# A change to a kernel

A Trainium2 kernel in Tile for eight cores. Each change is traced through the code before it is run; then its result is given, and at the end why.

## The inputs

From the reference program:

~~~python
kernel_name = 'mk_metaformer_d1_conv_nchw256_r4_a75ec5'
_drawn_inputs = setup_float32
def setup_float32(seed: int=0):
    np.random.seed(seed)
    _w = jnp.asarray
    def _rec_inputs():
        import jax
        import jax.numpy as jnp
        _gk = jax.random.key(0)
        x = 7.22e-05 + 1 * jax.random.normal(jax.random.fold_in(_gk, 1), (8, 64, 16, 16), jnp.float32)
        return x
    x = _rec_inputs()
    def _L0_conv_setup():
        import jax, jax.numpy as jnp
        import numpy as np
        key = jax.random.key(0)
        ks = jax.random.split(key, 7)
        B, C, H, W = (8, 64, 16, 16)
        Ck, Cv, Co = (32, 32, 64)
        s = lambda fan_in: 1.0 / np.sqrt(fan_in)
        return {'x': jax.random.normal(ks[0], (B, C, H, W), dtype=jnp.float32), 'w_kq': jax.random.normal(ks[1], (Ck, C), dtype=jnp.float32) * s(C), 'b_kq': jax.random.normal(ks[2], (Ck,), dtype=jnp.float32) * s(C), 'w_v': jax.random.normal(ks[3], (Cv, C), dtype=jnp.float32) * s(C), 'b_v': jax.random.normal(ks[4], (Cv,), dtype=jnp.float32) * s(C), 'w_o': jax.random.normal(ks[5], (Co, Cv), dtype=jnp.float32) * s(Cv), 'b_o': jax.random.normal(ks[6], (Co,), dtype=jnp.float32) * s(Cv)}
    _L0_conv_all = _L0_conv_setup()
    _L0_conv_in = {k: v for k, v in _L0_conv_all.items() if k in ('w_kq', 'b_kq', 'w_v', 'b_v', 'w_o', 'b_o')}
    del _L0_conv_all
    def _L0_ffn_setup():
        import jax, jax.numpy as jnp
        import numpy as np
        N_EXPERTS = 8
        TOP_K = 2
        key = jax.random.key(0)
        ks = jax.random.split(key, 5)
        B, T, C, E, H = (8, 512, 64, 8, 682)
        scale = 1.0 / np.sqrt(C)
        return {'x': jax.random.normal(ks[0], (B, T, C), dtype=jnp.float32), 'router_w': jax.random.normal(ks[1], (E, C), dtype=jnp.float32) * scale, 'w1': jax.random.normal(ks[2], (E, H, C), dtype=jnp.float32) * scale, 'w2': jax.random.normal(ks[3], (E, C, H), dtype=jnp.float32) * (1.0 / np.sqrt(H)), 'w3': jax.random.normal(ks[4], (E, H, C), dtype=jnp.float32) * scale}
    _L0_ffn_all = _L0_ffn_setup()
    _L0_ffn_in = {k: v for k, v in _L0_ffn_all.items() if k in ('router_w', 'w1', 'w2', 'w3')}
    del _L0_ffn_all
    return {'x': x, 'L0_conv_w_kq': _L0_conv_in['w_kq'], 'L0_conv_b_kq': _L0_conv_in['b_kq'], 'L0_conv_w_v': _L0_conv_in['w_v'], 'L0_conv_b_v': _L0_conv_in['b_v'], 'L0_conv_w_o': _L0_conv_in['w_o'], 'L0_conv_b_o': _L0_conv_in['b_o'], 'L0_ffn_router_w': _L0_ffn_in['router_w'], 'L0_ffn_w1': _L0_ffn_in['w1'], 'L0_ffn_w2': _L0_ffn_in['w2'], 'L0_ffn_w3': _L0_ffn_in['w3']}
def setup_float32(seed=0):
    import zlib
    import numpy as np
    out = dict(_drawn_inputs(seed))
    spreads = {}
    factors = {'L0_conv_b_kq': 4.796}
    for name, (base, spread) in spreads.items():
        noise = np.random.default_rng([zlib.crc32(name.encode()), seed]).standard_normal(out[name].shape)
        drawn = base * np.exp(spread * noise) if base else spread * noise
        out[name] = jnp.asarray(drawn.astype(out[name].dtype))
    for name, factor in factors.items():
        out[name] = (out[name] * factor).astype(out[name].dtype)
    return out
def setup_inputs():
    return {k: jnp.asarray(v).astype(jnp.bfloat16) for k, v in setup_float32(0).items()}
~~~

## The kernel

This version passes the check below.

~~~python
from concourse import mybir
F32 = mybir.dt.float32
BF = mybir.dt.bfloat16
ACT = mybir.ActivationFunctionType
OP = mybir.AluOpType
AX = mybir.AxisListType
ENG = mybir.EngineType
NE = 8
NM = 5
MAIN = 640
REM = 42
BASE0 = 0
CORES = ("core_a", "core_b", "hbm")
def input_shard_spec():
    return {
        "x": (CORES, None, None, None),
        "L0_ffn_w1": (CORES, None, None),
        "L0_ffn_w2": (CORES, None, None),
        "L0_ffn_w3": (CORES, None, None),
    }
def kernel(tc, ins, outs):
    nc = tc.nc
    ins = {k: v[tuple(slice(None) for _ in v.shape)] for k, v in ins.items()}
    out = outs[0][:, :, :, :]
    with tc.sbuf_pool(name="sb", bufs=1) as sb:
        wall = [
            sb.tile([128, NE, 384], BF, name="w13a"),
            sb.tile([128, NE, 320], BF, name="w13b"),
            sb.tile([128, NE, 384], BF, name="w2all"),
        ]
        every = sb.tile([64, NE, 256], BF, name="every")
        with tc.collective(
            replica_groups=[list(range(8))], shared_outs=[w[:] for w in wall] + [every[:]], sems=4
        ) as cc:
            with tc.manual_schedule(engines={ENG.PE, ENG.Activation, ENG.DVE, ENG.SP, ENG.Pool}):
                _body(tc, nc, sb, ins, out, cc, wall, every)
CAP = 128
def _body(tc, nc, sb, ins, out, cc, wall, every):
    x = ins["x"].rearrange("b c h w -> (b c) (h w)")
    w1, w3, w2 = (ins["L0_ffn_" + k].rearrange("e r c -> (e r) c") for k in ("w1", "w3", "w2"))
    def bcast(k, dst, src):
        inc = cc.remote_dma_broadcast_einops(dst[:], src, remote_sem=cc.sems[k], repeat="R p f -> S p R f")
        cc.wait_inc(cc.sems[k], inc, acquire=[dst[:]])
    def T(shape, dtype, name):
        return sb.tile(shape, dtype, name=name)
    xs = T([64, 256], BF, "xs")
    wkq = T([32, 64], BF, "wkq")
    wv = T([32, 64], BF, "wv")
    wo = T([64, 32], BF, "wo")
    bkq = T([32, 1], BF, "bkq")
    bv = T([32, 1], BF, "bv")
    bo = T([1, 64], BF, "bo")
    rw = T([8, 64], BF, "rw")
    w13n = [T([128, NM * 64], BF, f"wn{s}") for s in range(2)]
    w13r = [T([64, 64], BF, f"wr{s}") for s in range(2)]
    n2 = T([64, 704], BF, "n2")
    ones2 = T([128, 256], BF, "ones2")
    nc.vector.memset(ones2[:], 1.0)
    for s in range(2):
        nc.vector.memset(w13r[s][:], 0.0)
    nc.vector.memset(n2[:, 682:704], 0.0)
    nc.sync.dma_start(out=xs[:], in_=x)
    nc.scalar.dma_start(out=wkq[:], in_=ins["L0_conv_w_kq"])
    for s, w in enumerate((w1, w3)):
        nc.sync.dma_start(out=w13n[s][:], in_=w[0:MAIN].rearrange("(p m) c -> p (m c)", p=128))
    for s, w in enumerate((w1, w3)):
        nc.sync.dma_start(out=w13r[s][0:REM, :], in_=w[MAIN:682])
    nc.sync.dma_start(out=n2[:, 0:682], in_=w2)
    nc.sync.dma_start(out=rw[:], in_=ins["L0_ffn_router_w"])
    nc.sync.dma_start(out=bo[:], in_=ins["L0_conv_b_o"].unsqueeze(0))
    ident = T([128, 128], BF, "ident")
    nc.gpsimd.affine_select(
        out=ident[:], in_=ones2[:, 0:128], pattern=[[-1, 128]], compare_op=OP.is_equal, fill=0.0, base=0, channel_multiplier=1
    )
    nc.gpsimd.dma_start(out=bkq[:], in_=ins["L0_conv_b_kq"].unsqueeze(1))
    nc.gpsimd.dma_start(out=wo[:], in_=ins["L0_conv_w_o"])
    nc.gpsimd.dma_start(out=wv[:], in_=ins["L0_conv_w_v"])
    nc.gpsimd.dma_start(out=bv[:], in_=ins["L0_conv_b_v"].unsqueeze(1))
    tri = T([128, 128], BF, "tri")
    nc.gpsimd.affine_select(
        out=tri[:], in_=ones2[:, 0:128], pattern=[[1, 128]], compare_op=OP.is_ge, fill=0.0, base=0, channel_multiplier=-1
    )
    slot = T([128, 2 * CAP], BF, "slot")
    nc.gpsimd.iota(slot[:], pattern=[[1, 2 * CAP]], base=1, channel_multiplier=0, allow_small_or_imprecise_dtypes=True)
    w2r = T([128, NE, 64], BF, "w2r")
    nc.gpsimd.memset(w2r[:], 0.0)
    nc.scalar.preload_act_table_set("natural_log_exp_and_others")
    mean64 = T([64, 32], BF, "mean64")
    nc.vector.memset(mean64[:], 1.0 / 64)
    eps6 = T([128, 1], F32, "eps6")
    nc.vector.memset(eps6[:], 1e-6)
    eps5 = T([128, 1], F32, "eps5")
    nc.vector.memset(eps5[:], 1e-5)
    ones = T([1, 128], BF, "ones")
    nc.vector.memset(ones[:], 1.0)
    cen = T([64, 128], BF, "cen")
    for h in range(2):
        nc.vector.tensor_scalar(cen[:, 64 * h : 64 * h + 64], ident[0:64, 0:64], -1.0 / 64, None, op0=OP.add)
    wloc = [T([128, 384], BF, "l0"), T([128, 320], BF, "l1"), T([128, 384], BF, "l2")]
    with tc.psum_pool(name="ps1", bufs=1) as ps1:
        def pa(shape, dtype=F32):
            return ps1.tile(shape, dtype, name="pa", tag="a", bufs=7)
        p_warm = ps1.tile([128, 256], F32, name="p_warm", tag="w", bufs=1)
        def warm(n):
            for _ in range(n):
                nc.tensor.matmul(p_warm[:], lhsT=ident[:], rhs=ones2[:])
        p_xc = pa([64, 256])
        nc.tensor.matmul(p_xc[:], lhsT=cen[:, 0:64], rhs=xs[:])
        p_xc2 = pa([64, 256])
        nc.tensor.matmul(p_xc2[:], lhsT=cen[:, 0:64], rhs=xs[:])
        sq = T([64, 256], BF, "sq")
        nc.scalar.activation(sq[:], p_xc[:], ACT.Square)
        xc = T([64, 256], BF, "xc")
        nc.vector.tensor_copy(xc[:], p_xc2[:])
        p_w = pa([64, 32], BF)
        nc.tensor.transpose(p_w[:, 0:32], wkq[:], ident[0:32, 0:32])
        wkqT = T([64, 32], BF, "wkqT")
        nc.vector.tensor_copy(wkqT[:], p_w[:, 0:32])
        p_var = pa([32, 256])
        nc.tensor.matmul(p_var[:], lhsT=mean64[:], rhs=sq[:])
        p_kq = pa([32, 256])
        nc.tensor.matmul(p_kq[:], lhsT=wkqT[:], rhs=xc[:])
        p_vT = pa([128, 2])
        for i in range(2):
            nc.tensor.matmul(p_vT[:, i : i + 1], lhsT=sq[:, 128 * i : 128 * i + 128], rhs=mean64[:, 0:1])
        lr = T([32, 256], F32, "lr")
        nc.scalar.activation(lr[:], p_var[:], ACT.Ln, bias=eps6[0:32, :])
        r = T([32, 256], F32, "r")
        nc.scalar.activation(r[:], lr[:], ACT.Exp, scale=-0.5)
        lrT = T([128, 2], F32, "lrT")
        nc.scalar.activation(lrT[:], p_vT[:], ACT.Ln, bias=eps6[:])
        rT = T([128, 2], F32, "rT")
        nc.scalar.activation(rT[:], lrT[:], ACT.Exp, scale=-0.5)
        bkq32 = T([32, 1], F32, "bkq32")
        nc.vector.tensor_copy(bkq32[:], bkq[:])
        p_w13 = pa([128, 704], BF)
        for s in range(2):
            o = slice(64 * s, 64 * s + 64)
            for m in range(NM):
                nc.tensor.transpose(p_w13[o, 128 * m : 128 * m + 128], w13n[s][:, 64 * m : 64 * m + 64], ident[:])
        nc.scalar.copy(wloc[0][:], p_w13[:, 0:384])
        bcast(0, wall[0], wloc[0][:])
        p_sm = pa([128, 256], BF)
        nc.tensor.transpose(p_sm[0:32, 0:64], wo[:], ident[0:64, 0:64])
        for i in range(2):
            nc.tensor.transpose(p_sm[:, 128 + 64 * i : 192 + 64 * i], xs[:, 128 * i : 128 * i + 128], ident[0:64, 0:64])
        woT = T([32, 64], BF, "woT")
        nc.scalar.copy(woT[:], p_sm[0:32, 0:64])
        t0 = T([32, 256], BF, "t0")
        nc.vector.tensor_tensor(t0[:], p_kq[:], r[:], op=OP.mult)
        tb = T([32, 256], BF, "tb")
        nc.vector.tensor_scalar(tb[:], t0[:], bkq32[:], None, op0=OP.add)
        p_s = [pa([128, 256]) for _ in range(2)]
        for i in range(2):
            nc.tensor.matmul(p_s[i][:], lhsT=tb[:, 128 * i : 128 * i + 128], rhs=t0[:])
        p_v = pa([128, 136])
        nc.tensor.matmul(p_v[0:64, 0:64], lhsT=wv[:], rhs=woT[:])
        wvoT = T([64, 64], BF, "wvoT")
        nc.scalar.copy(wvoT[:], p_v[0:64, 0:64])
        nc.tensor.transpose(p_sm[0:64, 64:72], rw[:], ident[0:8, 0:8])
        bvb = T([32, 128], BF, "bvb")
        nc.vector.tensor_copy(bvb[:], bv[:].to_broadcast([32, 128]))
        nmx = T([128, 2], F32, "nmx")
        for i in range(2):
            nc.vector.tensor_reduce(nmx[:, i : i + 1], p_s[i][:], axis=AX.X, op=OP.max, negate=True)
        zz = T([128, 2], F32, "zz")
        rz = T([128, 2], F32, "rz")
        et = T([128, 2, 256], BF, "et")
        eT = T([128, 2, 256], BF, "eT")
        for i in range(2):
            nc.scalar.activation(
                et[:, i, :], p_s[i][:], ACT.Exp, bias=nmx[:, i : i + 1], accum_out=zz[:, i : i + 1]
            )
        rw0 = T([64, 8], BF, "rw0")
        nc.vector.tensor_copy(rw0[:], p_sm[0:64, 64:72])
        for s in range(2):
            o = slice(64 * s, 64 * s + 64)
            nc.tensor.transpose(p_w13[o, 640:704], w13r[s][:], ident[0:64, 0:64])
        nc.scalar.copy(wloc[1][:], p_w13[:, 384:704])
        bcast(1, wall[1], wloc[1][:])
        p_vv = pa([128, 2, 64])
        for i in range(2):
            nc.tensor.matmul(p_vv[:, i, :], lhsT=xc[:, 128 * i : 128 * i + 128], rhs=wvoT[:])
        nc.tensor.matmul(p_v[:, 64:128], lhsT=bvb[:], rhs=woT[:], start=True, stop=False)
        nc.tensor.matmul(p_v[:, 64:128], lhsT=ones[:], rhs=bo[:], start=False, stop=True)
        nc.tensor.matmul(p_v[:, 128:136], lhsT=cen[:], rhs=rw0[:])
        vT = T([128, 2, 64], BF, "vT")
        for i in range(2):
            nc.vector.tensor_scalar(vT[:, i, :], p_vv[:, i, :], rT[:, i : i + 1], None, op0=OP.mult)
        t32 = T([128, 2, 64], F32, "t32")
        p_eT = []
        for i in range(2):
            p = pa([128, 2, 128], BF)
            p_eT.append(p)
            for j in range(2):
                nc.tensor.transpose(p[:, j, :], et[:, i, 128 * j : 128 * j + 128], ident[:])
            nc.vector.tensor_copy(eT[:, i, :], p[:].rearrange("p a b -> p (a b)"))
            nc.vector.reciprocal(rz[:, i : i + 1], zz[:, i : i + 1])
        rwT = T([128, 2, 8], BF, "rwT")
        nc.vector.tensor_copy(rwT[:, 0, :], p_v[:, 128:136])
        bb = T([128, 64], F32, "bb")
        nc.vector.tensor_copy(bb[:], p_v[:, 64:128])
        xTb = T([128, 2, 64], F32, "xTb")
        nc.vector.tensor_tensor(
            xTb[:],
            p_sm[:, 128:256].rearrange("p (a c) -> p a c", a=2),
            bb[:].unsqueeze(1).to_broadcast([128, 2, 64]),
            op=OP.add,
        )
        nc.vector.tensor_tensor(rwT[:, 1, :], p_v[:, 128:136], rwT[:, 0, :], op=OP.subtract)
        p_o = []
        for i in range(2):
            p = pa([128, 64])
            p_o.append(p)
            for j in range(2):
                nc.tensor.matmul(
                    p[:], lhsT=eT[:, i, 128 * j : 128 * j + 128], rhs=vT[:, j, :], start=(j == 0), stop=(j == 1)
                )
        for i in range(2):
            nc.vector.scalar_tensor_tensor(
                t32[:, i, :], p_o[i][:], rz[:, i : i + 1], xTb[:, i, :], op0=OP.mult, op1=OP.add
            )
        p_w2 = pa([128, 384], BF)
        for m in range(NM):
            nc.tensor.transpose(p_w2[:, 64 * m : 64 * m + 64], n2[:, m:MAIN:NM], ident[0:64, 0:64])
        for h in range(2):
            nc.tensor.transpose(p_w2[64 * h : 64 * h + 64, 320:384], n2[:, MAIN:704], ident[0:64, 0:64])
        warm(2)
        td = T([128, 2, 2, 64], BF, "td")
        nc.scalar.copy(td[:, :, 0, :], t32[:])
        st = T([128, 2, 6], F32, "st")
        mv = T([128, 2, 2], F32, "mv")
        for i in range(2):
            nc.vector.bn_stats(st[:, i, :], t32[:, i, :])
        nc.vector.tensor_tensor(td[:, :, 1, :], t32[:], td[:, :, 0, :], op=OP.subtract)
        for i in range(2):
            nc.vector.bn_aggr(mv[:, i, :], st[:, i, :])
        p_t = pa([128, 2, 128], BF)
        for i in range(2):
            nc.tensor.transpose(p_t[:, i, :], td[:, i, :, :], ident[:])
        warm(2)
        lr2 = T([128, 2], F32, "lr2")
        nc.scalar.activation(lr2[:], mv[:, :, 1], ACT.Ln, bias=eps5[:])
        rs = T([128, 2], F32, "rs")
        nc.scalar.activation(rs[:], lr2[:], ACT.Exp, scale=-0.5)
        nc.scalar.copy(wloc[2][:], p_w2[:])
        bcast(2, wall[2], wloc[2][:])
        nc.scalar.preload_act_table_set("silu_and_others")
        hlT = T([128, 256], BF, "hlT")
        nc.vector.tensor_copy(hlT[:], p_t[:].rearrange("p a b -> p (a b)"))
        p_l = pa([128, 2, 8])
        for i in range(2):
            for j in range(2):
                nc.tensor.matmul(
                    p_l[:, i, :], lhsT=hlT[:, 128 * i : 128 * i + 128], rhs=rwT[:, j, :], start=(j == 0), stop=(j == 1)
                )
        warm(4)
        tn = T([128, 2, 2, 64], BF, "tn")
        for i in range(2):
            nc.vector.tensor_scalar(
                tn[:, i],
                t32[:, i, :].unsqueeze(1).to_broadcast([128, 2, 64]),
                mv[:, i, 0:1],
                rs[:, i : i + 1],
                op0=OP.subtract,
                op1=OP.mult,
            )
        top = T([128, 2, 8], F32, "top")
        for i in range(2):
            nc.vector.max(top[:, i, :], p_l[:, i, :])
        msk = T([128, 2, 8], BF, "msk")
        nc.vector.tensor_tensor(msk[:], p_l[:], top[:, :, 1:2].to_broadcast([128, 2, 8]), op=OP.is_ge)
        p_c = pa([128, 2, 8])
        nc.tensor.matmul(p_c[:, 0, :], lhsT=tri[:], rhs=msk[:, 0, :])
        nc.tensor.matmul(p_c[:, 1, :], lhsT=tri[:], rhs=msk[:, 1, :], start=True, stop=False)
        nc.tensor.matmul(p_c[:, 1, :], lhsT=ones2[:, 0:128], rhs=msk[:, 0, :], start=False, stop=True)
        p_n = pa([1, 8])
        for i in range(2):
            nc.tensor.matmul(p_n[:], lhsT=ones2[:, 0:1], rhs=msk[:, i, :], start=(i == 0), stop=(i == 1))
        warm(4)
        d = T([128, 2, 8], F32, "d")
        for i in range(2):
            nc.vector.tensor_scalar(
                d[:, i, :], p_l[:, i, :], top[:, i, 0:1], rs[:, i : i + 1], op0=OP.subtract, op1=OP.mult
            )
        th = T([128, 2, 8], F32, "th")
        nc.scalar.activation(th[:], d[:], ACT.Tanh, scale=0.5)
        rank = T([128, 2, 8], F32, "rank")
        nc.vector.tensor_tensor(rank[:], p_c[:], msk[:], op=OP.mult)
        cnt = T([1, 1], mybir.dt.int32, "cnt")
        nc.vector.tensor_reduce(cnt[:], p_n[:], axis=AX.X, op=OP.max)
        P = T([128, 2, NE, CAP], BF, "P")
        def onehot(eng, e, base):
            for i in range(2):
                eng.tensor_scalar(
                    P[:, i, e, :], slot[:, base : base + CAP], rank[:, i, e : e + 1], None, op0=OP.is_equal
                )
        for e in range(6):
            onehot(nc.vector, e, BASE0)
        for e in range(6, 8):
            onehot(nc.gpsimd, e, BASE0)
        den = T([128, 2, 8], F32, "den")
        nc.vector.tensor_scalar(den[:], th[:], -1.0, 1.0, op0=OP.mult, op1=OP.add)
        nc.vector.reciprocal(den[:], den[:])
        ee = T([128, 2, 2, 8], F32, "ee")
        nc.vector.scalar_tensor_tensor(ee[:, 0], th[:], 1.0, den[:], op0=OP.add, op1=OP.mult)
        nc.vector.tensor_tensor(ee[:, 1], ee[:, 0], msk[:], op=OP.mult)
        sums = T([128, 2, 2], F32, "sums")
        nc.vector.tensor_reduce(sums[:], ee[:], axis=AX.X, op=OP.add)
        S = T([128, 2], F32, "S")
        nc.vector.scalar_tensor_tensor(S[:], sums[:, 0], 1e-9, sums[:, 1], op0=OP.mult, op1=OP.add)
        nc.vector.reciprocal(S[:], S[:])
        g = T([128, 2, 8], BF, "g")
        nc.vector.tensor_tensor(g[:], ee[:, 1], S[:].unsqueeze(2).to_broadcast([128, 2, 8]), op=OP.mult)
    for h in range(2):
        o = slice(64 * h, 64 * h + 64)
        nc.gpsimd.tensor_copy(w2r[o, h::2, :], wall[2][o, h::2, 320:384])
    def wcol(e, m):
        return wall[0][:, e, 128 * m : 128 * m + 128] if m < 3 else wall[1][:, e, 128 * (m - 3) : 128 * m - 256]
    units = []
    for q in range(4):
        for e in (2 * q, 2 * q + 1):
            for m in range(NM):
                units.append([(e, wcol(e, m), slice(0, 128), wall[2][:, e, 64 * m : 64 * m + 64], m)])
        units.append(
            [(e, wall[1][:, e, 256:320], slice(64 * (e % 2), 64 * (e % 2) + 64), w2r[:, e, :], NM) for e in (2 * q, 2 * q + 1)]
        )
    NG = 11
    gs = T([128, NE], F32, "gs")
    PT = T([128, NE, 256], BF, "PT")
    X = T([128, NE, CAP], BF, "X")
    hs = T([128, 44, CAP], BF, "hs")
    hm = T([128, 44, CAP], BF, "hm")
    ys = T([128, NE, 64], BF, "ys")
    BUFS = {"h1": 2, "m": 3, "y": 2, "o": 1}
    with tc.psum_pool(name="ps2", bufs=1, reuse_waits="tile") as ps2:
        def gather(q, tag, copy):
            pX = ps2.tile([128, 2, CAP], F32, name="pX", tag=tag, bufs=BUFS[tag])
            for i in range(2):
                nc.tensor.matmul(
                    pX[:], lhsT=tn[:, i], rhs=P[:, i, 2 * q : 2 * q + 2, :], start=(i == 0), stop=(i == 1)
                )
            copy(X[:, 2 * q : 2 * q + 2, :], pX[:])
        def spread(q, copy):
            pT = ps2.tile([128, 2, 2, 128], BF, name="pT", tag="m", bufs=3)
            for e in range(2):
                for i in range(2):
                    nc.tensor.transpose(pT[:, e, i, :], P[:, i, 2 * q + e, :], ident[:])
            copy(PT[:, 2 * q : 2 * q + 2, :], pT[:].rearrange("p a b c -> p a (b c)"))
        def slot_gates():
            pg = ps2.tile([128, NE], F32, name="pg", tag="m", bufs=3)
            for e in range(NE):
                for i in range(2):
                    nc.tensor.matmul(
                        pg[:, e : e + 1], lhsT=P[:, i, e, :], rhs=g[:, i, e : e + 1], start=(i == 0), stop=(i == 1)
                    )
            nc.scalar.copy(gs[:], pg[:])
        def hidden(k):
            p1 = ps2.tile([128, 4, CAP], F32, name="p1", tag="h1", bufs=2)
            p3 = ps2.tile([128, 4, CAP], F32, name="p3", tag="m", bufs=3)
            for a in range(4):
                for e, w, cols, w2s, m in units[4 * k + a]:
                    nc.tensor.matmul(p1[cols, a, :], lhsT=w[0:64], rhs=X[0:64, e, :])
                    nc.tensor.matmul(p3[cols, a, :], lhsT=w[64:128], rhs=X[64:128, e, :])
            u = slice(4 * k, 4 * k + 4)
            nc.scalar.activation(hs[:, u, :], p1[:], ACT.Silu)
            nc.vector.tensor_tensor(hm[:, u, :], p3[:], hs[:, u, :], op=OP.mult)
        pye = {}
        def ymm(k):
            for u in range(4 * k, 4 * k + 4):
                q, j = divmod(u, 11)
                if j == 0:
                    pye[q] = ps2.tile([128, 2, 64], F32, name="p_ye", tag="y", bufs=2)
                for e, w, cols, w2s, m in units[u]:
                    nc.tensor.matmul(
                        pye[q][:, e % 2, :], lhsT=hm[:, u, :], rhs=w2s,
                        start=(j == 0), stop=(m == NM and e % 2 == 1),
                    )
                if j == 10:
                    for e in (2 * q, 2 * q + 1):
                        nc.scalar.mul(ys[:, e, :], pye[q][:, e % 2, :], gs[:, e : e + 1])
        def overflow():
            for e in range(NE):
                onehot(nc.vector, e, CAP - BASE0)
            slot_gates()
            for q in range(4):
                gather(q, "m", nc.vector.tensor_copy)
                spread(q, nc.vector.tensor_copy)
            for k in range(NG):
                hidden(k)
                ymm(k)
            p_f = ps2.tile([128, 2, 64], F32, name="p_f", tag="h1", bufs=2)
            for i in range(2):
                for e in range(NE):
                    nc.tensor.matmul(
                        p_f[:, i, :], lhsT=PT[:, e, 128 * i : 128 * i + 128], rhs=ys[:, e, :],
                        start=(e == 0), stop=(e == NE - 1),
                    )
            nc.vector.tensor_tensor(t32[:], t32[:], p_f[:], op=OP.add)
            nc.vector.tensor_copy(td[:, :, 0, :], t32[:])
            nc.vector.tensor_tensor(td[:, :, 1, :], t32[:], td[:, :, 0, :], op=OP.subtract)
        def combine(q):
            for e in (2 * q, 2 * q + 1):
                nc.tensor.matmul(p_y[0][:], lhsT=ys[:, e, :], rhs=PT[:, e, :], start=False, stop=(e == NE - 1))
        p_y = [None]
        for q, tag in enumerate(("y", "y", "o", "h1")[0:2]):
            gather(q, tag, nc.scalar.copy)
        for k in range(NG):
            hidden(k)
            if k == 0:
                gather(2, "o", nc.scalar.copy)
                gather(3, "y", nc.scalar.copy)
            if k == 1:
                slot_gates()
            if k >= 2:
                ymm(k - 2)
            if k in (2, 4, 6, 8):
                spread(k // 2 - 1, nc.scalar.copy)
            if k == 3:
                p_y[0] = ps2.tile([64, 256], F32, name="p_y", tag="o", bufs=1)
                for j in range(2):
                    for i in range(2):
                        nc.tensor.matmul(
                            p_y[0][:, 128 * i : 128 * i + 128], lhsT=td[:, i, j, :], rhs=ident[:],
                            start=(i == 0 and j == 0), stop=False,
                        )
            if k in (5, 8):
                combine((k - 5) // 3)
        ymm(NG - 2)
        combine(2)
        ymm(NG - 1)
        combine(3)
        p_y = p_y[0]
        yo = T([64, 256], BF, "yo")
        nc.vector.tensor_copy(yo[:], p_y[:])
    bcast(3, every, yo[:])
    o4 = out.rearrange("r c h w -> c r (h w)")
    for i, eng in enumerate((nc.sync, nc.scalar)):
        eng.dma_start(out=o4[32 * i : 32 * i + 32], in_=every[32 * i : 32 * i + 32, :, :])
~~~

## The check

Each version is built for the chip and then run in the instruction-level simulator with its race detector on. The run must end, and the outputs must be finite and agree with the reference within bounds. A version can fail by a data race, a semaphore race, a deadlock, NaN or inf, wrong values, a read of memory that it has not written, or a refusal by the build. The simulator fills memory that was never written with NaN and refuses most reads of bytes that still belong to an earlier tile. Tile gives a tile its slot at its first write; tiles of one tag take their slots in the order in which the code first writes them, while other ready work may be reordered; a deadlock over slots is found when the kernel is built.

## Change 1, to the kernel above

~~~diff
--- before.py
+++ after.py
@@ -289,16 +289,27 @@
         nc.vector.tensor_tensor(rank[:], p_c[:], msk[:], op=OP.mult)
         cnt = T([1, 1], mybir.dt.int32, "cnt")
         nc.vector.tensor_reduce(cnt[:], p_n[:], axis=AX.X, op=OP.max)
-        P = T([128, 2, NE, CAP], BF, "P")
-        def onehot(eng, e, base):
+        class Pass:
+            def __init__(self, name, base):
+                self.base = base
+                self.P = T([128, 2, NE, CAP], BF, name + "P")
+                self.gs = T([128, NE], F32, name + "gs")
+                self.PT = T([128, NE, 256], BF, name + "PT")
+                self.X = T([128, NE, CAP], BF, name + "X")
+                self.hs = T([128, 44, CAP], BF, name + "hs")
+                self.hm = T([128, 44, CAP], BF, name + "hm")
+                self.ys = T([128, NE, 64], BF, name + "ys")
+                self.pye = {}
+        one, two = Pass("a", BASE0), Pass("b", CAP - BASE0)
+        def onehot(z, eng, e):
             for i in range(2):
                 eng.tensor_scalar(
-                    P[:, i, e, :], slot[:, base : base + CAP], rank[:, i, e : e + 1], None, op0=OP.is_equal
+                    z.P[:, i, e, :], slot[:, z.base : z.base + CAP], rank[:, i, e : e + 1], None, op0=OP.is_equal
                 )
         for e in range(6):
-            onehot(nc.vector, e, BASE0)
+            onehot(one, nc.vector, e)
         for e in range(6, 8):
-            onehot(nc.gpsimd, e, BASE0)
+            onehot(one, nc.gpsimd, e)
         den = T([128, 2, 8], F32, "den")
         nc.vector.tensor_scalar(den[:], th[:], -1.0, 1.0, op0=OP.mult, op1=OP.add)
         nc.vector.reciprocal(den[:], den[:])
@@ -326,74 +337,67 @@
             [(e, wall[1][:, e, 256:320], slice(64 * (e % 2), 64 * (e % 2) + 64), w2r[:, e, :], NM) for e in (2 * q, 2 * q + 1)]
         )
     NG = 11
-    gs = T([128, NE], F32, "gs")
-    PT = T([128, NE, 256], BF, "PT")
-    X = T([128, NE, CAP], BF, "X")
-    hs = T([128, 44, CAP], BF, "hs")
-    hm = T([128, 44, CAP], BF, "hm")
-    ys = T([128, NE, 64], BF, "ys")
     BUFS = {"h1": 2, "m": 3, "y": 2, "o": 1}
     with tc.psum_pool(name="ps2", bufs=1, reuse_waits="tile") as ps2:
-        def gather(q, tag, copy):
+        def gather(z, q, tag, copy):
             pX = ps2.tile([128, 2, CAP], F32, name="pX", tag=tag, bufs=BUFS[tag])
             for i in range(2):
                 nc.tensor.matmul(
-                    pX[:], lhsT=tn[:, i], rhs=P[:, i, 2 * q : 2 * q + 2, :], start=(i == 0), stop=(i == 1)
+                    pX[:], lhsT=tn[:, i], rhs=z.P[:, i, 2 * q : 2 * q + 2, :], start=(i == 0), stop=(i == 1)
                 )
-            copy(X[:, 2 * q : 2 * q + 2, :], pX[:])
-        def spread(q, copy):
+            copy(z.X[:, 2 * q : 2 * q + 2, :], pX[:])
+        def spread(z, q, copy):
             pT = ps2.tile([128, 2, 2, 128], BF, name="pT", tag="m", bufs=3)
             for e in range(2):
                 for i in range(2):
-                    nc.tensor.transpose(pT[:, e, i, :], P[:, i, 2 * q + e, :], ident[:])
-            copy(PT[:, 2 * q : 2 * q + 2, :], pT[:].rearrange("p a b c -> p a (b c)"))
-        def slot_gates():
+                    nc.tensor.transpose(pT[:, e, i, :], z.P[:, i, 2 * q + e, :], ident[:])
+            copy(z.PT[:, 2 * q : 2 * q + 2, :], pT[:].rearrange("p a b c -> p a (b c)"))
+        def slot_gates(z):
             pg = ps2.tile([128, NE], F32, name="pg", tag="m", bufs=3)
             for e in range(NE):
                 for i in range(2):
                     nc.tensor.matmul(
-                        pg[:, e : e + 1], lhsT=P[:, i, e, :], rhs=g[:, i, e : e + 1], start=(i == 0), stop=(i == 1)
+                        pg[:, e : e + 1], lhsT=z.P[:, i, e, :], rhs=g[:, i, e : e + 1], start=(i == 0), stop=(i == 1)
                     )
-            nc.scalar.copy(gs[:], pg[:])
-        def hidden(k):
+            nc.scalar.copy(z.gs[:], pg[:])
+        def hidden(z, k):
             p1 = ps2.tile([128, 4, CAP], F32, name="p1", tag="h1", bufs=2)
             p3 = ps2.tile([128, 4, CAP], F32, name="p3", tag="m", bufs=3)
             for a in range(4):
                 for e, w, cols, w2s, m in units[4 * k + a]:
-                    nc.tensor.matmul(p1[cols, a, :], lhsT=w[0:64], rhs=X[0:64, e, :])
-                    nc.tensor.matmul(p3[cols, a, :], lhsT=w[64:128], rhs=X[64:128, e, :])
+                    nc.tensor.matmul(p1[cols, a, :], lhsT=w[0:64], rhs=z.X[0:64, e, :])
+                    nc.tensor.matmul(p3[cols, a, :], lhsT=w[64:128], rhs=z.X[64:128, e, :])
             u = slice(4 * k, 4 * k + 4)
-            nc.scalar.activation(hs[:, u, :], p1[:], ACT.Silu)
-            nc.vector.tensor_tensor(hm[:, u, :], p3[:], hs[:, u, :], op=OP.mult)
-        pye = {}
-        def ymm(k):
+            nc.scalar.activation(z.hs[:, u, :], p1[:], ACT.Silu)
+            nc.vector.tensor_tensor(z.hm[:, u, :], p3[:], z.hs[:, u, :], op=OP.mult)
+        def ymm(z, k):
             for u in range(4 * k, 4 * k + 4):
                 q, j = divmod(u, 11)
                 if j == 0:
-                    pye[q] = ps2.tile([128, 2, 64], F32, name="p_ye", tag="y", bufs=2)
+                    z.pye[q] = ps2.tile([128, 2, 64], F32, name="p_ye", tag="y", bufs=2)
                 for e, w, cols, w2s, m in units[u]:
                     nc.tensor.matmul(
-                        pye[q][:, e % 2, :], lhsT=hm[:, u, :], rhs=w2s,
+                        z.pye[q][:, e % 2, :], lhsT=z.hm[:, u, :], rhs=w2s,
                         start=(j == 0), stop=(m == NM and e % 2 == 1),
                     )
                 if j == 10:
                     for e in (2 * q, 2 * q + 1):
-                        nc.scalar.mul(ys[:, e, :], pye[q][:, e % 2, :], gs[:, e : e + 1])
+                        nc.scalar.mul(z.ys[:, e, :], z.pye[q][:, e % 2, :], z.gs[:, e : e + 1])
         def overflow():
             for e in range(NE):
-                onehot(nc.vector, e, CAP - BASE0)
-            slot_gates()
+                onehot(two, nc.vector, e)
+            slot_gates(two)
             for q in range(4):
-                gather(q, "m", nc.vector.tensor_copy)
-                spread(q, nc.vector.tensor_copy)
+                gather(two, q, "m", nc.vector.tensor_copy)
+                spread(two, q, nc.vector.tensor_copy)
             for k in range(NG):
-                hidden(k)
-                ymm(k)
+                hidden(two, k)
+                ymm(two, k)
             p_f = ps2.tile([128, 2, 64], F32, name="p_f", tag="h1", bufs=2)
             for i in range(2):
                 for e in range(NE):
                     nc.tensor.matmul(
-                        p_f[:, i, :], lhsT=PT[:, e, 128 * i : 128 * i + 128], rhs=ys[:, e, :],
+                        p_f[:, i, :], lhsT=two.PT[:, e, 128 * i : 128 * i + 128], rhs=two.ys[:, e, :],
                         start=(e == 0), stop=(e == NE - 1),
                     )
             nc.vector.tensor_tensor(t32[:], t32[:], p_f[:], op=OP.add)
@@ -401,22 +405,28 @@
             nc.vector.tensor_tensor(td[:, :, 1, :], t32[:], td[:, :, 0, :], op=OP.subtract)
         def combine(q):
             for e in (2 * q, 2 * q + 1):
-                nc.tensor.matmul(p_y[0][:], lhsT=ys[:, e, :], rhs=PT[:, e, :], start=False, stop=(e == NE - 1))
+                nc.tensor.matmul(p_y[0][:], lhsT=one.ys[:, e, :], rhs=one.PT[:, e, :], start=False, stop=(e == NE - 1))
         p_y = [None]
         for q, tag in enumerate(("y", "y", "o", "h1")[0:2]):
-            gather(q, tag, nc.scalar.copy)
+            gather(one, q, tag, nc.scalar.copy)
         for k in range(NG):
-            hidden(k)
+            hidden(one, k)
             if k == 0:
-                gather(2, "o", nc.scalar.copy)
-                gather(3, "y", nc.scalar.copy)
+                gather(one, 2, "o", nc.scalar.copy)
+                gather(one, 3, "y", nc.scalar.copy)
             if k == 1:
-                slot_gates()
+                slot_gates(one)
             if k >= 2:
-                ymm(k - 2)
+                ymm(one, k - 2)
             if k in (2, 4, 6, 8):
-                spread(k // 2 - 1, nc.scalar.copy)
+                spread(one, k // 2 - 1, nc.scalar.copy)
             if k == 3:
+                many = nc.values_load(
+                    cnt[0:1, 0:1], engines=[ENG.PE, ENG.Activation, ENG.DVE], min_val=0, max_val=256,
+                    skip_runtime_bounds_check_because="a count of 256 tokens",
+                )
+                with tc.If(many > CAP):
+                    overflow()
                 p_y[0] = ps2.tile([64, 256], F32, name="p_y", tag="o", bufs=1)
                 for j in range(2):
                     for i in range(2):
@@ -426,9 +436,9 @@
                         )
             if k in (5, 8):
                 combine((k - 5) // 3)
-        ymm(NG - 2)
+        ymm(one, NG - 2)
         combine(2)
-        ymm(NG - 1)
+        ymm(one, NG - 1)
         combine(3)
         p_y = p_y[0]
         yo = T([64, 256], BF, "yo")
~~~

### Trace

1. Hunks in order.
 - `class Pass` replaces the single `P`. It makes two sets of `P, gs, PT, X, hs, hm, ys, pye`, named `a…` with base 0 and `b…` with base 128.
 - `onehot` takes the pass and reads `slot[:, z.base : z.base + CAP]`.
 - The old `gs … ys` tiles are removed.
 - `gather`, `spread`, `slot_gates`, `hidden` and `ymm` take `z`. Tags and shapes are unaltered.
 - `overflow` runs on `two`, and `combine` reads `one`.
 - At k == 3, `nc.values_load(cnt…)` on PE, Activation and DVE, then `tc.If(many > CAP)` around `overflow()`, before `p_y[0]` takes tag "o". Earlier `overflow` was defined but never called.
 - No collective semaphore is touched.

2. Space. One set per partition: P 2·8·128·2 = 4096, gs 32, PT 4096, X 2048, hs 44·128·2 = 11264, hm 11264, ys 1024, together 33824 bytes. The change adds one set. The old set is the same size; `wall` is 17408 and `every` 4096; the remaining tiles are mostly a few hundred bytes to 2 KiB each. The total stays far below the roughly 208 KiB that the Trainium skill gives as usable. Names such as `bP`, `bX`, `bys` meet no existing `bv`, `bo`, `bb`, `bvb`.

3. Does every renamed read have a writer?
 - Pass one: `onehot(one, nc.vector, e)` for 0..5 and `onehot(one, nc.gpsimd, e)` for 6..7 fill `one.P`. `gather(one, 0)` and `gather(one, 1)` fill X for experts 0..3, then q = 2, 3 are gathered at k = 0. `hidden(one, 3)` takes units 12..15, which lie in q = 1. The first q = 2 unit is 22, in k = 5. `one.gs` is written at k = 1, and its first read is at unit 10, in `ymm(one, 2)` at k = 4. `one.PT` for q = 0 is written at k = 2 and read by `combine(0)` at k = 5.
 - Pass two: eight `onehot(two, …)` fill `two.P`; the gates, four gathers and four spreads follow, then `hidden(two, k)` and `ymm(two, k)`. `two.ys` is complete after unit 43, before `p_f`. No line outside `overflow` reads a tile of `two`, so an untaken branch leaves no unwritten read.

4. Would the inserted pass spoil pass one? At k = 3 pass one still needs X, hm and its open `pye[0]`. `self.X`, `self.hm` and `self.pye = {}` are separate per pass, so `two` writes none of them. Shared outputs are `t32` and `td`. The `tn` operations read `t32` earlier, and `p_y[0]` reads `td` after the If. The ordering is therefore the intended one: the residual is corrected before it enters `p_y`.

5. PSUM tags: h1 2, m 3, y 2, o 1, eight banks. At the If, `ymm(one, 0)` and `ymm(one, 1)` have run units 0..7, so `one.pye[0]` holds a y slot until unit 10 at k = 4. Tag y has been written in order by gather 0, gather 1, gather 3, `one.pye[0]`.
 - `two.pye[0]` takes the other slot, freed by a gather copy that precedes the branch.
 - `two.pye[1]` starts at unit 11. Can it find a slot? The candidate is the one `two.pye[0]` leaves after the two `nc.scalar.mul` at j == 10. Strict rotation would instead name `one.pye[0]`'s slot and stop for ever. Slots come from a free pool at first write, so the freed one serves. `two.pye[2]` and `[3]` go the same way.

6. Engine order within that chain. In `ymm(two, 2)` PE runs unit 10, then unit 11 must wait for ACT's two multiplies. ACT has in front of them the gate copy and the Silu of k = 0..2, whose PE inputs were issued earlier. DVE's product for k = 2 needs that Silu and `p3`, whose matmuls were issued earlier. No edge points to a later PE instruction, so no cycle arises.

7. The other tags. Tag m: `pg`, then alternating pX and pT, each drained by a DVE copy, then p3. One bank is enough to go on, and no pass-one m tile stays open beyond the reads already issued. Tag h1: p1 is read by Silu; `p_f` comes after all eleven. Tag "o": gather 2 was drained at k = 0, and `p_y` first writes after the If.

8. Accumulation bits. `two.pye[0]` lies in another bank than the open `one.pye[0]`, so its `start=(j == 0)` clears no bits of pass one; the Trainium skill limits that clear to the bank and quadrants written. In `p_f`, i = 1 starts when i = 0 is complete, and a clear drops bits, not data. `pg` follows the same sequence per column.

9. New operands. `cnt` is int32 [1, 1] in SBUF, written by `nc.vector.tensor_reduce(cnt[:], p_n[:]…)` before the load. The load's engines are PE, Activation and DVE; `overflow` uses exactly `nc.tensor`, `nc.scalar` and `nc.vector`, no GpSimd and no DMA. `min_val=0, max_val=256` covers a count of 256 tokens. `slot[:, 128:256]` is inside 2·CAP, and integers to 256 are exact in bf16. DVE reads at most one PSUM tensor in each new instruction.

10. Untaken branch: could a wait exist only inside it? PE's first read of `w2r` in code order becomes `two` unit 10, and pass one reads it at k = 4. Likewise p1 and p3 of k = 4 take slots whose last users in the code sit inside the If, while the actual users are pass one's. A builder that counted waits of a skipped branch as done would leave PE racing GpSimd, ACT or DVE. All these semaphores are generated, with the If scheduled as one unit. No printed line hand-writes a wait there, so the lines show no missing one; how `reuse_waits="tile"` joins the branches is not printed.

11. Values. The unmodified kernel passes without handling counts above 128. If the branch is not taken, pass one is arithmetically the same. If it is taken, ranks 129..256 match only `two.P`, ranks 1..128 only `one.P`, and masked-out ranks 0 match neither; no token is added twice.

12. Weighing. No certain fault is found. The riskiest new access is `two.pye[1]` beside the open `one.pye[0]`, closed by the two `nc.scalar.mul` that release `two.pye[0]` and by allocation from free slots. Residual risks are a slot deadlock, then a race from waits skipped with the branch. The forecast is a pass.

Verdict before the run: it passes the check (chance of passing: 69 in 100).

### Result

The version deadlocked.

~~~text
concourse.bass_interp.DeadlockException: Deadlock detected!
Tile p_ye_590 (needed by I-503, BassTileConditionalBlock from kernel.py::428) is waiting for a slot of tag 'y' of pool 'ps2' (bufs=2); only 1 of that tag's slots is held (by p_ye_471), but this control-flow block can't start until as many are free as its body uses.
If the tiles on a line above must be live at the same time, raise bufs= for their tag or give some of them another tag.
Core 0, ins I-799, InstMatmult from kernel.py::433 deadlocked waiting for instruction I-796, InstTensorCopy from kernel.py::404 to complete in instruction I-799
Core 0, ins I-799, InstMatmult from kernel.py::433 deadlocked waiting for instruction I-503, BassTileConditionalBlock from kernel.py::428 to start in instruction I-799
Core 0, ins I-800, InstMatmult from kernel.py::433 deadlocked waiting for instruction I-796, InstTensorCopy from kernel.py::404 to complete in instruction I-800
Core 0, ins I-800, InstMatmult from kernel.py::433 deadlocked waiting for instruction I-799, InstMatmult from kernel.py::433 to start in instruction I-800
Core 0, ins I-801, InstMatmult from kernel.py::433 deadlocked waiting for instruction I-797, InstTensorTensor from kernel.py::405 to complete in instruction I-801
Core 0, ins I-801, InstMatmult from kernel.py::433 deadlocked waiting for instruction I-800, InstMatmult from kernel.py::433 to start in instruction I-801
Core 0, ins I-802, InstMatmult from kernel.py::433 deadlocked waiting for instruction I-797, InstTensorTensor from kernel.py::405 to complete in instruction I-802
Core 0, ins I-802, InstMatmult from kernel.py::433 deadlocked waiting for instruction I-800, InstMatmult from /opt
~~~

## Trying a fix

The message says that the `tc.If` block needs `p_ye_590`, a tile of tag "y" with two slots, while `p_ye_471` holds one. The block cannot start until as many slots are free as its body uses. `ymm(one, 0)` at k == 2 opened `one.pye[0]`. Its last matmul is in unit 10, in `ymm(one, 2)` at k == 4, after the If. `overflow` writes four `p_ye` tiles of tag "y", so the block evidently asks for both slots. It waits for a release that the code places behind it. Step 5 assumed that one slot could be recycled inside the branch. The inserted If at k == 3 set this off. The branch needs accumulators in a tag with no open tile: "o" is drained after gather 2, and `p_y` comes later. `BUFS` adds up to all eight banks, so raising "y" is impossible.

~~~diff
--- before.py
+++ after.py
@@ -375,5 +375,6 @@
                 q, j = divmod(u, 11)
                 if j == 0:
-                    z.pye[q] = ps2.tile([128, 2, 64], F32, name="p_ye", tag="y", bufs=2)
+                    tag = "y" if z is one else "o"
+                    z.pye[q] = ps2.tile([128, 2, 64], F32, name="p_ye", tag=tag, bufs=BUFS[tag])
                 for e, w, cols, w2s, m in units[u]:
                     nc.tensor.matmul(
~~~

The branch now uses tags m, h1 and "o", none of which holds a tile that needs a later instruction. Its four accumulators follow one another in one slot: each next `start=(j == 0)` waits for two `nc.scalar.mul` whose inputs were issued earlier, and `p_y` takes the slot after the block. The bank total stays eight. The remaining risk is a second fault behind the deadlock, in the joining of waits after the untaken branch; it is judged smaller than the chance of a pass. Chance of passing: 83 in 100.

The patched version passed the check.

The run confirms that the block starts once its body leaves tag "y" alone; whether the check took the branch is not shown, and the patched version was not run on a chip. The patch cures the fault. It gives up the second accumulator slot inside `overflow`. "raising "y" is impossible" holds only while the other tags keep their banks. Placing the If before `ymm(one, 0)` is another, untested, place.

## Why change 1 failed

The deciding rule comes from the message: a control-flow block "can't start until as many are free as its body uses". Slots recycled inside the body do not lower that demand to one, and here, where `tc.manual_schedule` keeps the written order, slots released only by code after the block cannot meet it. Before the change `overflow` was defined but never called, so no block asked for slots while an accumulator was open.

On a chip. The build stops while the instructions are being ordered, so no program exists and nothing reaches a chip.

The trace in hindsight. Step 5 went wrong. It saw that "`one.pye[0]` holds a y slot until unit 10 at k = 4", and then asked only whether `two.pye[1]` could reuse the slot of `two.pye[0]`: "Slots come from a free pool at first write, so the freed one serves." That took slots to be handed out one by one inside the body, as in straight-line code. The block is scheduled as one unit, a fact that step 10 itself used, so its demand has to be met before it starts.

Step 6's "no cycle arises" followed only engine order and missed this edge. Step 12 named the right access and "a slot deadlock" as a residual risk, yet closed it with the multiplies inside the body. Step 7's finding on "o" holds, and the patched version rests on it: `two.pye` also uses that tag there. Its "One bank is enough to go on" for tag m rests on the same false assumption as step 5. It did no harm, because no m tile of pass one waits for code after the block.

To carry over. When a Tile `If` whose body allocates from a pool is placed among open tiles, count for each tag the slots the body uses against those that are free once the code before the block has run. Slots recycled inside the body, or, where `tc.manual_schedule` keeps the written order, released only by later code, do not help it start.
